# A change to a kernel

A Trainium2 kernel in raw Bass. Each change is traced through the code before it is run; then its result is given, and at the end why.

## The inputs

From the reference program:

~~~python
kernel_name = 'mk_gnn_preln_d1_gnn_r8_954763'
_drawn_inputs = setup_inputs
def setup_inputs(seed: int=0):
    np.random.seed(seed)
    _w = jnp.asarray
    def _rec_inputs():
        import jax
        import jax.numpy as jnp
        _gk = jax.random.key(seed)
        x = -0.000202 + 1 * jax.random.normal(jax.random.fold_in(_gk, 1), (12500, 128), jnp.float32)
        src = jax.random.randint(jax.random.fold_in(_gk, 2), (400000,), 0, 12500, jnp.int32)
        dst = jax.random.randint(jax.random.fold_in(_gk, 3), (400000,), 0, 12500, jnp.int32)
        _o = jnp.argsort(dst, stable=True)
        src = src[_o]
        dst = dst[_o]
        return (x, src, dst)
    x, src, dst = _rec_inputs()
    def _L0_gnn_setup():
        import jax, jax.numpy as jnp
        import numpy as np
        N_NODES = 6250
        N_EDGES = 100000
        DIM = 128
        BN_EPS = 1e-05
        key = jax.random.key(seed)
        ks = jax.random.split(key, 12)
        d = DIM
        s = 1.0 / np.sqrt(d)
        x = jax.random.normal(ks[0], (N_NODES, d), dtype=jnp.float32)
        edge_index = jax.random.randint(ks[1], (2, N_EDGES), 0, N_NODES, dtype=jnp.int64)
        W_msg = jax.random.uniform(ks[2], (d, d), jnp.float32, -s, s)
        b_msg = jax.random.uniform(ks[3], (d,), jnp.float32, -s, s)
        sa = 1.0 / np.sqrt(2 * d)
        W_att = jax.random.uniform(ks[4], (2 * d, 1), jnp.float32, -sa, sa)
        b_att = jax.random.uniform(ks[5], (1,), jnp.float32, -sa, sa)
        W_ih = jax.random.uniform(ks[6], (3 * d, d), jnp.float32, -s, s)
        b_ih = jax.random.uniform(ks[7], (3 * d,), jnp.float32, -s, s)
        W_hh = jax.random.uniform(ks[8], (3 * d, d), jnp.float32, -s, s)
        b_hh = jax.random.uniform(ks[9], (3 * d,), jnp.float32, -s, s)
        gamma = jnp.ones((d,), jnp.float32)
        beta = jnp.zeros((d,), jnp.float32)
        return {'x': x, 'edge_index': edge_index, 'W_msg': W_msg, 'b_msg': b_msg, 'W_att': W_att, 'b_att': b_att, 'W_ih': W_ih, 'b_ih': b_ih, 'W_hh': W_hh, 'b_hh': b_hh, 'gamma': gamma, 'beta': beta}
    _L0_gnn_all = _L0_gnn_setup()
    _L0_gnn_in = {k: v for k, v in _L0_gnn_all.items() if k in ('W_msg', 'b_msg', 'W_att', 'b_att', 'W_ih', 'b_ih', 'W_hh', 'b_hh', 'gamma', 'beta')}
    del _L0_gnn_all
    return {'x': x, 'src': src, 'dst': dst, 'L0_gnn_W_msg': _L0_gnn_in['W_msg'], 'L0_gnn_b_msg': _L0_gnn_in['b_msg'], 'L0_gnn_W_att': _L0_gnn_in['W_att'], 'L0_gnn_b_att': _L0_gnn_in['b_att'], 'L0_gnn_W_ih': _L0_gnn_in['W_ih'], 'L0_gnn_b_ih': _L0_gnn_in['b_ih'], 'L0_gnn_W_hh': _L0_gnn_in['W_hh'], 'L0_gnn_b_hh': _L0_gnn_in['b_hh'], 'L0_gnn_gamma': _L0_gnn_in['gamma'], 'L0_gnn_beta': _L0_gnn_in['beta']}
def setup_inputs(seed=0):
    import zlib
    import numpy as np
    out = dict(_drawn_inputs(seed))
    spreads = {'L0_gnn_gamma': (1.0, 0.2), 'L0_gnn_beta': (0.0, 0.1)}
    factors = {'L0_gnn_b_ih': 4.688, 'L0_gnn_b_hh': 4.889}
    for name, (base, spread) in spreads.items():
        noise = np.random.default_rng([zlib.crc32(name.encode()), seed]).standard_normal(out[name].shape)
        drawn = base * np.exp(spread * noise) if base else spread * noise
        out[name] = jnp.asarray(drawn.astype(out[name].dtype))
    for name, factor in factors.items():
        out[name] = (out[name] * factor).astype(out[name].dtype)
    return out
~~~

## The kernel

This version passes the check below. Parts that the changes do not touch are left out, as marked.

~~~python
from contextlib import ExitStack
import concourse.bass as bass
from concourse import mybir
F32 = mybir.dt.float32
BF16 = mybir.dt.bfloat16
I32 = mybir.dt.int32
U32 = mybir.dt.uint32
ALU = mybir.AluOpType
ACT = mybir.ActivationFunctionType
AX_X = mybir.AxisListType.X
ENGINE = mybir.EngineType
P = 128
CHUNK = 512
TPC = CHUNK // P
EPS = 1e-5
UNITS = 44
TILES_U = 40
GROUP = 10
GROUPS_U = TILES_U // GROUP
WIN = 64
BLOCKS = UNITS - 1
PAIR = 2
PAIRS_B = P // PAIR
BATCH = 8
BEATS = PAIRS_B // BATCH
PER_BEAT = TILES_U // BEATS
PARTS = 32
PARTS_AT = 3
DENSE_AT = 8
GRU_AT = (2, 14, 26)
RZ_AT = (8, 20, 32)
U_AT = (9, 21, 33)
N_AT = (13, 25, 37)
NEW_AT = (14, 26, 38)
ROWS_RING = 10
GATES_RING = 8
STEP = 80
BOUNDED = "node ids: 0 to the number of nodes by their definition, then held at the first dense node"
def slices_of(part, total):
    more = total % PARTS
    first = part * (total // PARTS) + min(part, more)
    return range(first, first + total // PARTS + (part < more))
def up(n, m):
    return -(-n // m) * m
def tiles_of(width):
    return [(j, min(P, width - j * P)) for j in range(-(-width // P))]
def wait_reuse(engine, semaphore, times):
    if not (isinstance(times, int) and times <= 0):
        engine.wait_ge(semaphore, times)
def gnn_program(nc, x, src, dst, W_msg, b_msg, W_att, b_att, W_ih, b_ih, W_hh, b_hh, gamma, beta, out):
    NODES, D = x.shape
    EDGES = src.shape[0]
    assert D == P and EDGES % P == 0
    TILES = EDGES // P
    ROW = D + 1
    WIDE = D + 2
    HI = -(-NODES // P)
    CHUNKS = -(-NODES // CHUNK)
    LAST = NODES - (CHUNKS - 1) * CHUNK
    D0 = NODES - BLOCKS * P
    SPARSE = UNITS * TILES_U
    GROUPS = UNITS * GROUPS_U
    GEDGES = GROUP * P
    GROWS = GROUPS // 2
    STEPS = -(-D0 // STEP)
    LAST_STEP = D0 - (STEPS - 1) * STEP
    GRU_UNITS = UNITS - 2
    KEYS = 2 * HI
    QCOLS = up(BLOCKS * PAIRS_B, 2 * P) // P
    QHALF = QCOLS // 2
    QTILES = QCOLS * P
    COARSE = next(r for r in range(30, 0, -1) if TILES % r == 0)
    FINE = TILES // COARSE
    assert TILES % 2 == 1 and SPARSE < TILES and FINE <= P and GROWS <= P and HI <= P and 5 * GROWS <= 512 and KEYS <= 256
    assert DENSE_AT + PARTS == TILES_U and UNITS % 2 == 0 and GROUPS_U % 2 == 0 and STEPS > 2 * GRU_UNITS and TILES_U % GATES_RING == TILES_U % ROWS_RING == 0
    table = nc.dram_tensor("node_table", (NODES, ROW), F32, kind="Internal").ap()
    hT_dram = nc.dram_tensor("hT_spill", (P, NODES), F32, kind="Internal").ap()
    b_dram = nc.dram_tensor("dst_scores", (HI * P,), F32, kind="Internal").ap()
    tile_starts = nc.dram_tensor("tile_starts", (COARSE, FINE), I32, kind="Internal").ap()
    idx_dram = nc.dram_tensor("sparse_src", (P, SPARSE), U32, kind="Internal").ap()
    rel_dram = nc.dram_tensor("sparse_dst", (P, SPARSE), F32, kind="Internal").ap()
    lo_dram = nc.dram_tensor("dense_lo", (P, QTILES), BF16, kind="Internal").ap()
    key_dram = nc.dram_tensor("dense_key", (P, 2 * QTILES), BF16, kind="Internal").ap()
    hn_dram = nc.dram_tensor("dense_new", (P, BLOCKS * P), F32, kind="Internal").ap()
    slow_agg = nc.dram_tensor("slow_agg", (NODES, D), F32, kind="Internal").ap()
    b_row = b_dram.rearrange("(o n) -> o n", o=1)
    b_col = b_dram.rearrange("(n o) -> n o", o=1)
    def width_of(c):
        return LAST if c == CHUNKS - 1 else CHUNK
    with ExitStack() as ctx:
        def sb(name, shape, dt=F32):
            return ctx.enter_context(nc.sbuf_tensor(name, shape, dt))
        def sem(name):
            return ctx.enter_context(nc.semaphore(name))
        def sems(name, n):
            return [sem(f"{name}{i}") for i in range(n)]
        AGG_W = up(D0 + WIN, 4)
        A_W = HI * P
        A1_AT, A0_AT = AGG_W, AGG_W + A_W
        M_AT = A0_AT + A_W
        big = sb("big", [P, M_AT + HI * WIDE])
        def part(at, width, rows=P):
            return big[0:rows, at:at + width]
        agg = part(0, AGG_W)
        a_buf = [part(A0_AT, A_W).rearrange("p (h d) -> p h d", d=P), part(A1_AT, A_W).rearrange("p (h d) -> p h d", d=P)]
        m_all = part(M_AT, HI * WIDE).rearrange("p (h d) -> p h d", d=WIDE)
        spot = [A1_AT]
        def place(width, rows=P):
            spot[0] += width
            return part(spot[0] - width, width, rows)
# ... lines 111 to 124 left out
        his = [place(QHALF * P) for _ in range(2)]
        b_turned = big[0:HI, A0_AT:A0_AT + P]
        assert spot[0] <= M_AT
        spot[0] = 0
# ... lines 129 to 147 left out
        X_AT = up(NODES, P)
        x_again = part(X_AT, HI * P).rearrange("p (t d) -> p t d", d=P)
        X_EARLY = (A0_AT - X_AT) // (4 * P)
        X_QUADS = (HI - 1) // 4
        X_DMAS = X_QUADS + HI - 4 * X_QUADS
        assert X_AT + HI * P <= M_AT and X_AT >= A1_AT
        spot[0] = M_AT
        s_row = place(ROW)
        s_score = place(1)
        s_agg = place(P)
        s_att = place(1)
        s_msg = place(P)
        s_same = place(P)
        s_dstrow_i = place(P).bitcast(I32)
        s_dstrow = place(P)
        s_edge_i = place(2).bitcast(I32)
        s_edge = place(2)
        s_idx = place(2).bitcast(U32)
        s_new = place(P)
        s_zero = place(P)
        s_nodes = place(P)
        s_h = place(P)
        ones_end = place(P)
        ident_end = place(P)
        small = sb("small", [P, 12])
        eps, b_rz, gamma_c, beta_c = small[:, 0:1], small[:, 1:3], small[:, 3:4], small[:, 4:5]
        bad_row, bn_mv, bn = small[:, 5:6], small[:, 6:8], small[:, 8:12]
        lane = sb("lane", [P, WIN])
        lane_lo = sb("lane_lo", [P, P, 2], BF16)
        lane_key = sb("lane_key", [P, KEYS], BF16)
        gates = sb("gates", [P, 6, P])
        b_gates = sb("b_gates", [P, 6])
        group_at = sb("group_at", [1, GROUPS], I32)
        bad = sb("bad", [P, 5])
        bad_all = sb("bad_all", [1, 1], I32)
        set_idx = sb("set_idx", [P, 2, TILES_U], U32)
        set_rel = sb("set_rel", [P, 2, TILES_U])
        set_lo = sb("set_lo", [P, 2, PAIRS_B], BF16)
        set_key = sb("set_key", [P, 2, 2 * PAIRS_B], BF16)
        set_score = sb("set_score", [P, 2, P])
        set_win = sb("set_win", [P, 2, GROUPS_U, WIN])
        row_ring = sb("row_ring", [P, ROWS_RING, ROW])
        gate_ring = sb("gate_ring", [P, GATES_RING, WIN])
        lo_hot = sb("lo_hot", [P, 2, BATCH // 2, P, 2], BF16)
        key_hot = sb("key_hot", [P, 2, HI, BATCH, 2], BF16)
        h_blk = sb("h_blk", [P, 2, P])
        n_blk = sb("n_blk", [P, P])
        z_blk = sb("z_blk", [P, P])
        agg_blk = sb("agg_blk", [P, P])
        bn_all = sb("bn_all", [P, BLOCKS + STEPS, 6])
        ps = ctx.enter_context(nc.psum_tensor("ps", [P, 8, 512], F32))
        AM_BANK, SP_BANK, GRU_BANK = 4, 5, 7
        def ps_rows(b, j):
            return ps[:, 2 + 2 * b + j // 2, (j % 2) * 256:(j % 2) * 256 + WIDE]
        def ps_pairs(q, j):
            return ps[:, 2 * (q % 2) + j // 2, (j % 2) * 256:(j % 2) * 256 + KEYS].rearrange("p (h w) -> p h w", w=2)
        def ps_quad(q):
            return ps[:, 2 * (q % 2):2 * (q % 2) + 2, :].rearrange("p b (t k) -> p (b t) k", t=2)[:, :, 0:KEYS].rearrange(
                "p t (h w) -> p h t w", w=2)
        def gru_sums(w):
            return [ps[:, GRU_BANK, g * P:g * P + w] for g in range(4)]
        table_consts = sem("table_consts")
        gru_consts = sem("gru_consts")
        consts_made = sem("consts_made")
        waits_passed = sem("waits_passed")
        search_loaded = sem("search_loaded")
        sparse_loaded = sem("sparse_loaded")
        bases_loaded = sem("bases_loaded")
        x_loaded = sems("x_loaded", 4)
        stats_done = sem("stats_done")
        mv_done = sem("mv_done")
        std_done = sem("std_done")
        rstd_done = sem("rstd_done")
        z_done = sem("z_done")
        z_turned = sem("z_turned")
        h_done = sem("h_done")
        rows_summed = sem("rows_summed")
        rows_done = sem("rows_done")
        table_stored = sem("table_stored")
        h_stored = sems("h_stored", 2)
        line = sem("dve_line")
# ... lines 229 to 256 left out
        groups_added = sem("groups_added")
        hots_ready = sem("hots_ready")
        pairs_built = sem("pairs_built")
        pairs_kept = sem("pairs_kept")
# ... lines 261 to 305 left out
        def if_slow(eng, engine):
            eng.wait_ge(bad_known, 1)
            _, (total,) = nc.values_load_multi_w_load_instructions(
                bad_all[0:1, 0:1], engines=[engine], min_val=0, max_val=EDGES,
                skip_runtime_bounds_check_because="a count of windows: 0 to their number")
            register = eng.alloc_register(f"slow_{engine.name}")
            eng.reg_mov(register, total)
            return eng.If_ne(register, 0)
        def group_bases(first, n, engine):
            _, values = nc.values_load_multi_w_load_instructions(
                group_at[0:1, bass.ds(first, n)], engines=[engine], min_val=0, max_val=D0,
                skip_runtime_bounds_check_because=BOUNDED)
            return list(values)
        def set_ready(engine, p, par):
            last = isinstance(p, int) and 2 * p + par == BLOCKS
            engine.wait_ge(set_loaded[par], 16 * 8 * p + 16 * (6 if last else 8))
        def h_ready(engine, p, par, m):
            engine.wait_ge(h_loaded[(par + m) % 2], 16 * (3 * (p - 1) + (3 * par + m) // 2 + 1))
        def gru_at(p, par, m):
            u = 2 * p + par
            return 3 * (u - 2) + m
        def nodes_of(p, par, m):
            u = 2 * p + par
            if m == 0:
                return D0 + (u - 2) * P, P
            return (2 * (u - 2) + m - 1) * STEP, STEP
        def all_slow_tiles(eng, slow_tile):
            slow_tile(0, 0)
            slow_tile(0, 1)
            with eng.Fori(1, TILES // 2) as q:
                slow_tile(q, 0)
                slow_tile(q, 1)
            slow_tile(TILES // 2, 0)
        block = ctx.enter_context(nc.Block())
        @block.sync
        def _(sp):
            def load_x(c):
                wait_reuse(sp, z_done, c - 3)
                if width_of(c) == CHUNK:
                    sp.dma_start(xbuf[:, c % 4, :, :], x[c * CHUNK:(c + 1) * CHUNK, :].rearrange("(t p) d -> p t d", p=P)
                                 ).then_inc(x_loaded[c % 4], 16)
                else:
                    for j, n in tiles_of(LAST):
                        sp.dma_start(xbuf[0:n, c % 4, j, :], x[c * CHUNK + j * P:c * CHUNK + j * P + n, :]
                                     ).then_inc(x_loaded[c % 4], 16)
            def store_h(c):
                sp.wait_ge(h_done, c + 1)
                sp.dma_start(hT_dram[:, c * CHUNK:c * CHUNK + width_of(c)], hbuf[:, c % 2, 0:width_of(c)]
                             ).then_inc(h_stored[c % 2], 16)
            def store_rows(c):
                sp.wait_ge(rows_done, c + 1)
                if width_of(c) == CHUNK:
                    sp.dma_start(table[c * CHUNK:(c + 1) * CHUNK, :].rearrange("(t p) d -> p t d", p=P),
                                 m_all[:, c * TPC:(c + 1) * TPC, 0:ROW]).then_inc(table_stored, 16)
                else:
                    for j, n in tiles_of(LAST):
                        sp.dma_start(table[c * CHUNK + j * P:c * CHUNK + j * P + n, :],
                                     m_all[0:n, c * TPC + j, 0:ROW]).then_inc(table_stored, 16)
            load_x(0)
            with nc.allow_non_contiguous_dma(reason="one destination per tile of edges"):
                sp.dma_start(coarse.bitcast(I32), dst.rearrange("(o r e) -> o r e", o=1, r=COARSE)[:, :, 0].broadcast_to((P, COARSE))
                             ).then_inc(search_loaded, 16)
                sp.dma_start(tile_starts, dst.rearrange("(r f e) -> r f e", f=FINE, e=P)[:, :, 0]
# ... lines 369 to 373 left out
            sp.dma_start(w_table[:, ROW:WIDE], W_att[D:2 * D, :]).then_inc(table_consts, 16)
            sp.dma_start(b_table[:, 0:D], b_msg.rearrange("(o d) -> o d", o=1).broadcast_to((P, D))
                         ).then_inc(table_consts, 16)
            sp.dma_start(b_table[:, ROW:WIDE], b_att.rearrange("(o d) -> o d", o=1).broadcast_to((P, 1))
                         ).then_inc(table_consts, 16)
            load_x(3)
# ... lines 380 to 409 left out
            def store_dense(half):
                sp.wait_ge(edges_kept, 14 + 6 * half)
                cols = slice(half * QHALF * P, (half + 1) * QHALF * P)
                sp.dma_start(lo_dram[:, cols], lo_out[half].bitcast(BF16)).then_inc(dense_stored, 16)
                cols = slice(2 * half * QHALF * P, 2 * (half + 1) * QHALF * P)
                sp.dma_start(key_dram[:, cols], key_out[half].bitcast(BF16)).then_inc(dense_stored, 16)
# ... lines 416 to 419 left out
            sp.wait_ge(scores_stored, 16)
            sp.dma_start(set_score[:, 1, :], b_row[:, D0:D0 + P].broadcast_to((P, P))).then_inc(first_score, 16)
            sp.wait_ge(sparse_stored, 32)
            sp.wait_ge(dense_stored, 64)
            sp.wait_ge(bases_made, 1)
            def load_set(p, par):
# ... lines 426 to 429 left out
                if not known or u < BLOCKS:
                    sp.dma_start(set_lo[:, par, :], lo_dram[:, bass.ds(u * PAIRS_B, PAIRS_B)]
                                 ).then_inc(set_loaded[par], 16)
                    sp.dma_start(set_key[:, par, :], key_dram[:, bass.ds(u * 2 * PAIRS_B, 2 * PAIRS_B)]
                                 ).then_inc(set_loaded[par], 16)
                for g, base in enumerate(group_bases(u * GROUPS_U, GROUPS_U, ENGINE.SP)):
                    sp.dma_start(set_win[:, par, g, :], b_row[:, bass.ds(base, WIN)].broadcast_to((P, WIN))
                                 ).then_inc(set_loaded[par], 16)
                if not known or u < BLOCKS - 1:
                    sp.dma_start(set_score[:, par, :], b_row[:, bass.ds(u * P + (D0 + P), P)].broadcast_to((P, P))
                                 ).then_inc(score_loaded[par], 16)
            def load_h(p, par, m):
                at, w = nodes_of(p, par, m)
                sp.dma_start(h_blk[:, (par + m) % 2, 0:w], hT_dram[:, bass.ds(at, w)]
                             ).then_inc(h_loaded[(par + m) % 2], 16)
            def next_set(p, par):
                u = 2 * p + par
                wait_reuse(sp, tiles_summed, u * TILES_U)
                sp.sem_inc(waits_passed, 1)
                wait_reuse(sp, pairs_built, u * (2 * BEATS))
                sp.sem_inc(waits_passed, 1)
                if not isinstance(u, int) or u + 1 < BLOCKS - 1:
                    sp.wait_ge(gates_dense, u + 1)
                sp.sem_inc(waits_passed, 1)
                load_set(*((p, 1) if par == 0 else (p + 1, 0)))
            def store_new(p, par):
                u = 2 * p + par
                sp.wait_ge(new_done, gru_at(p, par, 0) + 1)
                sp.sem_inc(waits_passed, 1)
                sp.dma_start(hn_dram[:, bass.ds((u - 2) * P, P)], h_blk[:, par, :]).then_inc(new_stored, 16)
                sp.wait_ge(new_stored, (u - 1) * 16)
                sp.sem_inc(waits_passed, 1)
# ... lines 462 to 490 left out
            def load_x_quad(t):
                sp.dma_start(x_again[:, t:t + 4, :], x[t * P:(t + 4) * P, :].rearrange("(t p) d -> p t d", p=P)
                             ).then_inc(x_back, 16)
# ... lines 494 to 512 left out
            with if_slow(sp, ENGINE.SP):
                sp.wait_ge(new_back, 16)
                sp.wait_ge(slow_zeroed, 1)
                for t in range(HI):
                    n = min(P, NODES - t * P)
                    sp.dma_start(slow_agg[t * P:t * P + n, :], s_zero[0:n, :]).then_inc(slow_cleared, 16)
                sp.wait_ge(slow_cleared, 16 * HI)
                def slow_tile(q, par):
                    t = 2 * q + par
                    wait_reuse(sp, slow_scattered[1 - par], (q + par) * 16)
                    sp.sem_inc(waits_passed, 1)
                    sp.dma_start(s_edge_i[:, 0:1], src[bass.ds(t * P, P)].rearrange("(e o) -> e o", o=1)
                                 ).then_inc(slow_src[par], 16)
                    sp.dma_start(s_edge_i[:, 1:2], dst[bass.ds(t * P, P)].rearrange("(e o) -> e o", o=1)
                                 ).then_inc(slow_dst[par], 16)
                    sp.dma_start(s_dstrow_i, dst[bass.ds(t * P, P)].rearrange("(o e) -> o e", o=1).broadcast_to((P, P))
                                 ).then_inc(slow_dsts[par], 16)
# ... lines 530 to 532 left out
                def slow_step(k, at, w, dense):
                    wait_reuse(sp, slow_new, k)
                    sp.sem_inc(waits_passed, 1)
                    if dense is not None:
                        wait_reuse(sp, slow_stored, dense * 16)
                        sp.sem_inc(waits_passed, 1)
                    sp.dma_start(s_nodes[0:w, :], slow_agg[bass.ds(at, w), :]).then_inc(slow_nodes, 16)
                    sp.dma_start(s_h[:, 0:w], hT_dram[:, bass.ds(at, w)]).then_inc(slow_nodes, 16)
                    if dense is not None:
                        sp.wait_ge(slow_new, k + 1)
                        sp.sem_inc(waits_passed, 1)
                        sp.dma_start(hn_dram[:, bass.ds(dense * P, P)], s_h).then_inc(slow_stored, 16)
# ... lines 545 to 565 left out
        def _(pool):
# ... lines 567 to 570 left out
            nc.gpsimd.iota(q_at, [[PAIR * P, QCOLS]], base=D0, channel_multiplier=PAIR,
                           allow_small_or_imprecise_dtypes=True).then_inc(consts_made, 1)
            nc.gpsimd.iota(lane[:, :], [[1, WIN]], base=0, channel_multiplier=0,
                           allow_small_or_imprecise_dtypes=True).then_inc(consts_made, 1)
            nc.gpsimd.iota(lane_lo[:, :, :], [[1, P], [0, 2]], base=0, channel_multiplier=0,
                           allow_small_or_imprecise_dtypes=True).then_inc(consts_made, 1)
            nc.gpsimd.iota(lane_key[:, :], [[1, KEYS]], base=0, channel_multiplier=0,
                           allow_small_or_imprecise_dtypes=True).then_inc(consts_made, 1)
            nc.gpsimd.memset(m_all[:, HI - 1, :], 0.0).then_inc(consts_made, 1)
            pool.wait_ge(consts_made, 9)
            nc.gpsimd.affine_select(out=ident, in_=ones, compare_op=ALU.is_equal, fill=0.0, base=0,
                                    pattern=[[1, P]], channel_multiplier=-1).then_inc(consts_made, 1)
            def found(c):
                return bass.IndirectOffsetOnAxis(ap=q_idx.bitcast(U32)[:, c:c + 1], axis=0)
            def half_of(buffers, half, width):
                return buffers[half].bitcast(I32)[:, 0:QHALF * width].rearrange("p (c e) -> p c e", e=width)
# ... lines 587 to 608 left out
            def gather(par, i):
                nc.gpsimd.indirect_dma_start(
                    row_ring[:, i % ROWS_RING, :], None, table,
                    bass.IndirectOffsetOnAxis(ap=set_idx[:, par, i:i + 1], axis=0)).then_inc(gathered[i % ROWS_RING], 16)
            def unit(p, par):
                u = 2 * p + par
                set_ready(pool, p, par)
                for i in range(TILES_U):
                    wait_reuse(pool, tiles_summed, u * TILES_U + (i + 1 - ROWS_RING))
                    gather(par, i)
# ... lines 619 to 631 left out
            with if_slow(pool, ENGINE.Pool):
                pool.wait_ge(slow_cleared, 16 * HI)
                def slow_tile(q, par):
                    def edge(i):
                        return bass.IndirectOffsetOnAxis(ap=s_idx[:, i:i + 1], axis=0)
                    pool.wait_ge(slow_idx, 2 * q + (par + 1))
                    pool.sem_inc(waits_passed, 1)
                    nc.gpsimd.indirect_dma_start(s_row, None, table, edge(0)).then_inc(slow_rows[par], 16)
                    nc.gpsimd.indirect_dma_start(s_score, None, b_col, edge(1)).then_inc(slow_scores[par], 16)
                    nc.gpsimd.indirect_dma_start(s_agg, None, slow_agg, edge(1)).then_inc(slow_aggs[par], 16)
                    pool.wait_ge(slow_made, 2 * q + (par + 1))
                    pool.sem_inc(waits_passed, 1)
                    nc.gpsimd.indirect_dma_start(slow_agg, edge(1), s_new, None).then_inc(slow_scattered[par], 16)
                all_slow_tiles(pool, slow_tile)
        @block.scalar
        def _(act):
            def keep_edges(e):
# ... lines 649 to 655 left out
                elif e < 20:
# ... lines 657 to 661 left out
                    else:
                        nc.scalar.copy(key_out[half].bitcast(BF16).rearrange("e (t w) -> e t w", w=2)[:, cols, :],
                                       ps[:, bank, 0:n * P].unsqueeze(2).broadcast_to((P, n * P, 2))).then_inc(edges_kept, 1)
                elif e < 22:
                    g = 3 * (e - 20)
                    nc.scalar.copy(gates[:, g:g + 3, :], ps[:, bank, 0:3 * P].rearrange("p (g d) -> p g d", d=P)
                                   ).then_inc(edges_kept, 1)
                else:
                    act.wait_ge(sparse_stored, 32)
                    nc.scalar.copy(b_turned, ps[0:HI, bank, 0:P]).then_inc(edges_kept, 1)
            def cast_lo(half):
                act.wait_ge(lo_made, half + 1)
                nc.scalar.copy(near[half], near[half].bitcast(I32)).then_inc(lo_cast, 1)
# ... lines 675 to 700 left out
            def gate(p, par, i):
                u = 2 * p + par
                slot = i % GATES_RING
                wait_reuse(act, tiles_summed, u * TILES_U + (i + 1 - GATES_RING))
                act.wait_ge(gathered[i % ROWS_RING], (u * (TILES_U // ROWS_RING) + (i // ROWS_RING + 1)) * 16)
                nc.scalar.activation(gate_ring[:, slot, :], set_win[:, par, i // GROUP, :], ACT.Sigmoid,
                                     bias=row_ring[:, i % ROWS_RING, D:ROW]).then_inc(gates_ready, 1)
            def dense_gate(par, h, score):
                return nc.scalar.activation(a_buf[par][:, h, :], set_score[:, score, :], ACT.Sigmoid,
                                            bias=m_all[:, h, D:ROW])
            def gru_rz(k, w):
                act.wait_ge(gru_summed, k + 1)
                wait_reuse(act, new_done, k)
                nc.scalar.activation(n_blk[:, 0:w], gru_sums(w)[0], ACT.Sigmoid, bias=b_rz[:, 0:1])
                nc.scalar.activation(z_blk[:, 0:w], gru_sums(w)[1], ACT.Sigmoid, bias=b_rz[:, 1:2]).then_inc(rz_done, 1)
            def gru_n(k, w):
                act.wait_ge(u_done, k + 1)
                nc.scalar.activation(n_blk[:, 0:w], n_blk[:, 0:w], ACT.Tanh, bias=b_gates[:, 2:3]).then_inc(n_done, 1)
            def unit(p, par):
# ... lines 720 to 724 left out
                for s in range(TILES_U):
                    gate(p, par, s)
                    if ahead and s >= DENSE_AT:
# ... lines 728 to 730 left out
                        if not known or u:
                            act.wait_ge(block_parts, (u - 1) * PARTS + (part + 1))
                        for h in slices_of(part, HI):
                            last = dense_gate(1 - par, h, par)
                        if part == PARTS - 1:
# ... lines 736 to 742 left out
            act.wait_ge(first_score, 16)
            for h in range(HI):
                last = dense_gate(0, h, 1)
            last.then_inc(gates_dense, 1)
# ... lines 747 to 760 left out
                def slow_tile(q, par):
                    act.wait_ge(slow_rows[par], q * 16 + 16)
                    act.wait_ge(slow_scores[par], q * 16 + 16)
                    nc.scalar.activation(s_att, s_row[:, D:ROW], ACT.Sigmoid, bias=s_score).then_inc(slow_att, 1)
                all_slow_tiles(act, slow_tile)
                def slow_step(k, w):
                    act.wait_ge(slow_sums, k + 1)
                    nc.scalar.activation(n_blk[:, 0:w], gru_sums(w)[0], ACT.Sigmoid, bias=b_rz[:, 0:1])
                    nc.scalar.activation(z_blk[:, 0:w], gru_sums(w)[1], ACT.Sigmoid, bias=b_rz[:, 1:2]
                                         ).then_inc(slow_rz, 1)
                    act.wait_ge(slow_u, k + 1)
                    nc.scalar.activation(n_blk[:, 0:w], n_blk[:, 0:w], ACT.Tanh, bias=b_gates[:, 2:3]).then_inc(slow_n, 1)
# ... lines 773 to 788 left out
        def _(dve):
            made = [0]
            def link(ins):
                made[0] += 1
                ins.then_inc(line, 1)
                dve.wait_ge(line, made[0])
            def at(row, width):
                return row.unsqueeze(2).broadcast_to((P, row.shape[1], width))
            def find_rows():
                dve.wait_ge(search_loaded, 32)
                below = cmps[0][:, 0:QCOLS * COARSE].rearrange("p (c r) -> p c r", r=COARSE)
                link(nc.vector.tensor_tensor(below, coarse.bitcast(I32).unsqueeze(1).broadcast_to((P, QCOLS, COARSE)),
                                             at(q_at, COARSE), ALU.is_lt))
                link(nc.vector.tensor_reduce(q_cnt, below, AX_X, ALU.add))
                link(nc.vector.tensor_scalar(q_row, q_cnt, -1.0, 0.0, ALU.add, ALU.max))
                nc.vector.tensor_copy(q_idx.bitcast(U32), q_row).then_inc(rows_found, 1)
            def count_below(half, rows, width):
                cols = slice(half * QHALF, (half + 1) * QHALF)
                below = cmps[half][:, 0:QHALF * width].rearrange("p (c e) -> p c e", e=width)
                link(nc.vector.tensor_tensor(below, rows.bitcast(I32)[:, 0:QHALF * width].rearrange("p (c e) -> p c e", e=width),
                                             at(q_at[:, cols], width), ALU.is_lt))
                link(nc.vector.tensor_reduce(q_cnt[:, cols], below, AX_X, ALU.add))
                return cols
            def find_tiles(half):
                dve.wait_ge(near_gathered[half], 16 * QHALF)
                cols = count_below(half, near[half], FINE)
                link(nc.vector.tensor_scalar(q_tmp[:, cols], q_cnt[:, cols], -1.0, 0.0, ALU.add, ALU.max))
                link(nc.vector.scalar_tensor_tensor(out=q_tile[:, cols], in0=q_row[:, cols], scalar=float(FINE),
                                                    in1=q_tmp[:, cols], op0=ALU.mult, op1=ALU.add))
                nc.vector.tensor_copy(q_idx.bitcast(U32)[:, cols], q_tile[:, cols]).then_inc(tiles_found, 1)
            def find_firsts(half):
                dve.wait_ge(tile_gathered[half], 16 * QHALF)
                cols = count_below(half, wins[half], P)
                link(nc.vector.scalar_tensor_tensor(out=q_first[:, cols], in0=q_tile[:, cols], scalar=float(P),
                                                    in1=q_cnt[:, cols], op0=ALU.mult, op1=ALU.add))
                nc.vector.tensor_scalar(q_idx.bitcast(U32)[:, cols], q_first[:, cols], float(EDGES - P), None, ALU.min
                                        ).then_inc(firsts_found, 1)
# ... lines 826 to 844 left out
            def sparse_windows():
# ... lines 846 to 848 left out
                rows = dst_rows.bitcast(I32).rearrange("g (c e) -> g c e", c=2)
                first, last, late = (n_blk[0:GROWS, 2 * i:2 * i + 2] for i in range(3))
                nc.vector.tensor_scalar(first, rows[:, :, 0], float(D0), None, ALU.min)
                link(nc.vector.tensor_scalar(last, rows[:, :, GEDGES - 1], float(D0 - 1), None, ALU.min))
                link(nc.vector.tensor_tensor(last, last, first, ALU.subtract))
                link(nc.vector.tensor_scalar(late, last, float(WIN), None, ALU.is_ge))
                nc.vector.tensor_reduce(bad[0:GROWS, 2:3], late, AX_X, ALU.add)
                for c in range(2):
                    last = nc.vector.tensor_scalar(dst_rows[:, c * GEDGES:(c + 1) * GEDGES], rows[:, c, :],
                                                   first[:, c:c + 1], None, ALU.subtract)
                last.then_inc(rel_made, 1)
                done, early = n_blk[0:1, 8:8 + GRU_UNITS], n_blk[0:1, 64:64 + GRU_UNITS]
# ... lines 861 to 867 left out
            for c in range(CHUNKS + 3):
# ... lines 869 to 889 left out
                if 0 <= c - 3 < CHUNKS:
                    d, r = c - 3, (c - 3) % 2
                    dve.wait_ge(rows_summed, d + 1)
                    if width_of(d) == CHUNK:
                        for half in range(2):
                            last = nc.vector.tensor_tensor(
                                m_all[:, d * TPC + 2 * half:d * TPC + 2 * half + 2, :],
                                ps[:, 2 + 2 * r + half, :].rearrange("p (t d) -> p t d", t=2)[:, :, 0:WIDE],
                                b_table.unsqueeze(1).broadcast_to((P, 2, WIDE)), ALU.add)
                    else:
                        for j, n in tiles_of(LAST):
                            last = nc.vector.tensor_tensor(m_all[0:n, d * TPC + j, :], ps_rows(r, j)[0:n, :],
                                                           b_table[0:n, :], ALU.add)
                    last.then_inc(rows_done, 1)
                if c == 1:
                    dve.wait_ge(table_consts, 16 * 5)
                    find_rows()
                if c == 4:
                    sparse_windows()
                if c in (6, 8):
                    find_tiles((c - 6) // 2)
                if c in (10, 12):
                    find_firsts((c - 10) // 2)
                if c == 18:
                    make_keys(0)
            make_keys(1)
            dve.wait_ge(line, made[0])
            nc.vector.tensor_reduce(bad_row[:, :], bad[:, :], AX_X, ALU.add).then_inc(bad_counted, 1)
            dve.wait_ge(gru_consts, 16 * 10)
            nc.vector.tensor_tensor(b_rz[:, :], b_gates[:, 0:2], b_gates[:, 3:5], ALU.add).then_inc(b_rz_made, 1)
            dve.wait_ge(bad_summed, 1)
            nc.vector.tensor_copy(bad_all[:, :], ps[0:1, 7, 0:1]).then_inc(bad_known, 1)
            dve.wait_ge(edges_kept, 22)
            dve.wait_ge(dense_stored, 64)
            link(nc.vector.memset(agg, 0.0))
            def lo_hots(b, s, first):
                nc.vector.tensor_tensor(
                    lo_hot[:, b, :, :, :], lane_lo[:, :, :].unsqueeze(1).broadcast_to((P, BATCH // 2, P, 2)),
                    set_lo[:, s, first:first + BATCH].rearrange("p (j w) -> p j w", w=2).unsqueeze(2).broadcast_to(
                        (P, BATCH // 2, P, 2)), ALU.is_equal)
            def key_hots(b, s, first):
                nc.vector.tensor_tensor(
                    key_hot[:, b, :, :, :],
                    lane_key[:, :].rearrange("p (h w) -> p h w", w=2).unsqueeze(2).broadcast_to((P, HI, BATCH, 2)),
                    set_key[:, s, first:first + 2 * BATCH].rearrange("p (j w) -> p j w", w=2).unsqueeze(1).broadcast_to(
                        (P, HI, BATCH, 2)), ALU.is_equal).then_inc(hots_ready, 1)
            def hots_lo_of(p, par, beat):
                u = 2 * p + par
                known = isinstance(u, int)
                nxt = beat == BEATS - 1
                s = 1 - par if nxt else par
                b = (beat + 1) % 2
                first = 0 if nxt else (beat + 1) * BATCH
                wait_reuse(dve, pairs_built, u * (2 * BEATS) + 2 * beat)
                lo_hots(b, s, first)
            def hots_key_of(p, par, beat):
                nxt = beat == BEATS - 1
                s = 1 - par if nxt else par
                b = (beat + 1) % 2
                first = 0 if nxt else (beat + 1) * 2 * BATCH
                key_hots(b, s, first)
            def mask(p, par, i):
                u = 2 * p + par
                dve.wait_ge(gates_ready, u * TILES_U + (i + 1))
                hot = gate_ring[:, i % GATES_RING, :]
                nc.vector.scalar_tensor_tensor(out=hot, in0=lane[:, :], scalar=set_rel[:, par, i:i + 1], in1=hot,
                                               op0=ALU.is_equal, op1=ALU.mult).then_inc(masks_ready, 1)
            def add_group(g, slot, base):
                dve.wait_ge(tiles_summed, g * GROUP + GROUP)
                wait_reuse(dve, groups_added, g)
                window = agg[:, bass.ds(base, WIN)]
                nc.vector.tensor_tensor(window, ps[:, SP_BANK + slot % 2, 0:WIN], window, ALU.add).then_inc(groups_added, 1)
            def keep_pairs(p, par, q):
                u = 2 * p + par
                if q == 0:
                    dve.wait_ge(gates_dense, u + 1)
                dve.wait_ge(pairs_built, u * (2 * BEATS) + (q + 1))
                a = a_buf[par][:, :, q * BATCH:(q + 1) * BATCH].rearrange("p h (t w) -> p h t w", w=2)
                nc.vector.tensor_tensor(a, ps_quad(q), a, ALU.mult).then_inc(pairs_kept, 1)
            def keep_block(b):
                dve.wait_ge(block_parts, b * PARTS + PARTS)
                wait_reuse(dve, gru_summed, b * 3 - 2)
                nc.vector.tensor_copy(agg_blk[:, :], ps[:, AM_BANK, 0:P]).then_inc(block_kept, 1)
            def gru_u(k, w):
                dve.wait_ge(rz_done, k + 1)
                t = n_blk[:, 0:w]
                nc.vector.scalar_tensor_tensor(out=t, in0=gru_sums(w)[3], scalar=b_gates[:, 5:6], in1=t,
                                               op0=ALU.add, op1=ALU.mult).then_inc(gru_line, 1)
                dve.wait_ge(gru_line, k * 4 + 1)
                nc.vector.tensor_tensor(t, gru_sums(w)[2], t, ALU.add).then_inc(u_done, 1)
            def gru_new(k, b, w, new, entry):
                dve.wait_ge(n_done, k + 1)
                h = h_blk[:, b, 0:w]
                nc.vector.tensor_tensor(h, h, n_blk[:, 0:w], ALU.subtract).then_inc(gru_line, 1)
                dve.wait_ge(gru_line, k * 4 + 2)
                nc.vector.tensor_tensor(h, z_blk[:, 0:w], h, ALU.mult).then_inc(gru_line, 1)
                dve.wait_ge(gru_line, k * 4 + 3)
                nc.vector.tensor_tensor(new, n_blk[:, 0:w], h, ALU.add).then_inc(gru_line, 1)
                dve.wait_ge(gru_line, k * 4 + 4)
                nc.vector.bn_stats(bn_all[:, bass.ds(entry, 1), :].rearrange("p o s -> p (o s)"), new
                                   ).then_inc(new_done, 1)
            def gru_new_at(p, par, m):
                u = 2 * p + par
                nodes, w = nodes_of(p, par, m)
                if m == 0:
                    gru_new(gru_at(p, par, m), par, w, h_blk[:, par, :], u - 2)
                else:
                    gru_new(gru_at(p, par, m), (par + m) % 2, w, agg[:, bass.ds(nodes, w)], (u - 2) * 2 + (BLOCKS + m - 1))
# ... lines 998 to 1052 left out
            with if_slow(dve, ENGINE.DVE):
                nc.vector.memset(s_zero, 0.0).then_inc(slow_zeroed, 1)
                def slow_tile(q, par):
# ... lines 1056 to 1062 left out
                    nc.vector.tensor_copy(s_idx, s_edge).then_inc(slow_idx, 1)
                    nc.vector.tensor_scalar(s_same, s_dstrow, s_edge[:, 1:2], None, ALU.is_equal)
                    dve.wait_ge(slow_att, t + 1)
                    nc.vector.tensor_scalar(s_msg, s_row[:, 0:D], s_att, None, ALU.mult).then_inc(slow_msg, 1)
# ... lines 1067 to 1107 left out
            for c in range(CHUNKS):
# ... lines 1109 to 1116 left out
                last.then_inc(o_done, 1)
        @block.tensor
        def _(pe):
            def turn_edges(e):
                bank = 6 + e % 2
                wait_reuse(pe, edges_kept, e - 1)
                if e < 8:
# ... lines 1124 to 1126 left out
                    for i in range(5):
                        at = c * GEDGES + (j + i) * P
                        last = nc.tensor.transpose(ps[:, bank, i * GROWS:(i + 1) * GROWS], rows[:, at:at + P],
                                                   ident[0:GROWS, 0:GROWS])
                elif e < 20:
# ... lines 1132 to 1135 left out
                    for i in range(min(4, QHALF - 4 * g)):
                        last = nc.tensor.transpose(ps[:, bank, i * P:(i + 1) * P],
                                                   rows[:, (4 * g + i) * P:(4 * g + i + 1) * P], ident[:, :])
                elif e < 22:
                    pe.wait_ge(gru_consts, 16 * 10)
                    for i in range(3):
                        last = nc.tensor.transpose(ps[:, bank, i * P:(i + 1) * P], gates_nat[:, 3 * (e - 20) + i, :],
                                                   ident[:, :])
                else:
                    pe.wait_ge(rows_done, CHUNKS)
                    last = nc.tensor.transpose(ps[0:HI, bank, 0:P], m_all[:, :, ROW], ident[:, :])
                last.then_inc(edges_turned, 1)
            pe.wait_ge(consts_made, 10)
            for c in range(CHUNKS + 2):
                if 0 <= c - 1 < CHUNKS:
# ... lines 1151 to 1153 left out
                    for j, n in tiles_of(width_of(d)):
                        last = nc.tensor.transpose(ps[:, r, j * P:j * P + n], zbuf[0:n, r, j, :], ident[0:n, 0:n])
                    last.then_inc(z_turned, 1)
                if 0 <= c - 2 < CHUNKS:
                    d, r = c - 2, (c - 2) % 2
                    if d == 0:
                        pe.wait_ge(table_consts, 16 * 5)
                    pe.wait_ge(h_done, d + 1)
                    wait_reuse(pe, rows_done, d - 1)
                    for j, n in tiles_of(width_of(d)):
                        last = nc.tensor.matmul(ps_rows(r, j)[0:n, :], hbuf[:, r, j * P:j * P + n], w_table,
                                                start=True, stop=True)
                    last.then_inc(rows_summed, 1)
                if 5 <= c < 13:
                    turn_edges(c - 5)
                if 20 <= c < 26:
                    turn_edges(c - 12)
            for e in range(14, 23):
                turn_edges(e)
            pe.wait_ge(bad_counted, 1)
            pe.wait_ge(edges_kept, 23)
            nc.tensor.matmul(ps[:, 7, 0:1], ones, bad_row[:, :], start=True, stop=True).then_inc(bad_summed, 1)
            pe.wait_ge(bad_known, 1)
            pe.wait_ge(b_rz_made, 1)
            def scatter(p, par, i):
                u = 2 * p + par
                pe.wait_ge(masks_ready, u * TILES_U + (i + 1))
                if i % GROUP == 0:
                    wait_reuse(pe, groups_added, u * GROUPS_U + (i // GROUP - 1))
                nc.tensor.matmul(ps[:, SP_BANK + i // GROUP % 2, 0:WIN], row_ring[:, i % ROWS_RING, 0:D],
                                 gate_ring[:, i % GATES_RING, :], start=i % GROUP == 0, stop=i % GROUP == GROUP - 1
                                 ).then_inc(tiles_summed, 1)
            def build(p, par, q):
                u = 2 * p + par
                b = q // 2 % 2
                pe.wait_ge(hots_ready, u * BEATS + (q // 2 + 1))
                wait_reuse(pe, pairs_kept, u * (2 * BEATS) + (q - 1))
                for j in range(4):
                    t = 4 * (q % 2) + j
                    last = nc.tensor.matmul(ps_pairs(q, j), lo_hot[:, b, t // 2, :, t % 2], key_hot[:, b, :, t, :],
                                            start=True, stop=True)
                last.then_inc(pairs_built, 1)
            def block_part(par, h):
                return nc.tensor.matmul(ps[:, AM_BANK, 0:P], m_all[:, h, 0:D], a_buf[1 - par][:, h, :],
                                        start=h == 0, stop=h == HI - 1)
            def gru_sum(total, w, a, h):
                *rz_sums, i_n, h_n = total
                for g, both in enumerate(rz_sums):
                    nc.tensor.matmul(both, gates[:, 3 + g, :], h, start=True, stop=False)
                    nc.tensor.matmul(both, gates[:, g, :], a, start=False, stop=True)
                nc.tensor.matmul(h_n, gates[:, 5, :], h, start=True, stop=True)
                return nc.tensor.matmul(i_n, gates[:, 2, :], a, start=True, stop=True)
            def gru(p, par, m):
                u, k = 2 * p + par, gru_at(p, par, m)
                nodes, w = nodes_of(p, par, m)
                h_ready(pe, p, par, m)
                wait_reuse(pe, u_done, k)
                if m == 0:
                    pe.wait_ge(block_kept, u - 1)
                    a = agg_blk[:, :]
                else:
                    pe.wait_ge(groups_added, u * GROUPS_U)
                    a = agg[:, bass.ds(nodes, w)]
                gru_sum(gru_sums(w), w, a, h_blk[:, (par + m) % 2, 0:w]).then_inc(gru_summed, 1)
            def unit(p, par):
                u = 2 * p + par
                known = isinstance(u, int)
                builds = not known or u < BLOCKS
                sums = not known or u >= 1
                for s in range(TILES_U):
                    scatter(p, par, s)
                    if builds and s % PER_BEAT in (0, 2):
                        build(p, par, 2 * (s // PER_BEAT) + (s % PER_BEAT) // 2)
                    if sums and s == PARTS_AT:
                        pe.wait_ge(pairs_kept, u * (2 * BEATS))
                        wait_reuse(pe, block_kept, u - 1)
                    if sums and PARTS_AT <= s < PARTS_AT + PARTS:
                        for h in slices_of(s - PARTS_AT, HI):
                            last = block_part(par, h)
                        last.then_inc(block_parts, 1)
# ... lines 1234 to 1256 left out
            with if_slow(pe, ENGINE.PE):
                def slow_tile(q, par):
                    pe.wait_ge(slow_msg, 2 * q + (par + 1))
                    nc.tensor.matmul(ps[:, SP_BANK, 0:P], s_same, s_msg, start=True, stop=True).then_inc(slow_summed, 1)
                all_slow_tiles(pe, slow_tile)
                def slow_step(k, w):
                    pe.wait_ge(slow_nodes, 32 * k + 32)
                    nc.tensor.transpose(ps[:, SP_BANK, 0:w], s_nodes[0:w, :], ident_end[0:w, 0:w]).then_inc(slow_turned, 1)
                    pe.wait_ge(slow_kept, k + 1)
                    gru_sum(gru_sums(w), w, agg_blk[:, 0:w], s_h[:, 0:w]).then_inc(slow_sums, 1)
# ... lines 1267 to 1272 left out
            for c in range(CHUNKS):
                pe.wait_ge(y_done, c + 1)
                wait_reuse(pe, o_done, c - 3)
                for j, n in tiles_of(width_of(c)):
                    at = c * CHUNK + j * P
                    last = nc.tensor.transpose(ps[0:n, c % 4, j * P:(j + 1) * P], big[:, at:at + n], ident_end)
                last.then_inc(y_turned, 1)
_INS = ['x', 'src', 'dst', 'L0_gnn_W_msg', 'L0_gnn_b_msg', 'L0_gnn_W_att', 'L0_gnn_b_att', 'L0_gnn_W_ih',
        'L0_gnn_b_ih', 'L0_gnn_W_hh', 'L0_gnn_b_hh', 'L0_gnn_gamma', 'L0_gnn_beta']
def kernel(**inputs):
# ... lines 1283 to 1288 left out
    for name in _INS:
        a = _np.ascontiguousarray(inputs[name])
        arrays[f"in_{name}_dram"] = a
        args.append(nc.dram_tensor(f"in_{name}_dram", a.shape, _mybir.dt.from_np(a.dtype), kind="ExternalInput").ap())
    shape = inputs['x'].shape
    args.append(nc.dram_tensor("out_0_dram", shape, _mybir.dt.float32, kind="ExternalOutput").ap())
# ... lines 1295 to 1298 left out
~~~

## The check

Each version is built for the chip and then run in the instruction-level simulator with its race detector on. The run must end, and the outputs must be finite and agree with the reference within bounds. A version can fail by a data race, a semaphore race, a deadlock, NaN or inf, wrong values, a read of memory that it has not written, or a refusal by the build. The simulator fills memory that was never written with NaN and refuses most reads of bytes that still belong to an earlier tile. The race detector takes semaphore waits and drains, with what follows from them, as order. Queue order serves between TensorE's matmuls and transposes, except in the row-tile case below; on another engine it does not order a compute instruction's write after an earlier compute instruction's read, whatever the distance. It also counts as data races, when nothing orders them, two engines on one PSUM bank and 32-partition quadrant, reads included; two matmuls from different row tiles of one tiling mode into one bank and quadrant; and two Pool instructions in which different Q7 cores both read or both write the same 16 partitions, the cores being counted from each operand's start partition. A wait on an engine's compute instruction covers its earlier compute instructions. Most reads of SBUF or PSUM bytes last written under another tensor's name are refused, padding included.

## Change 1, to the kernel above

~~~diff
--- before.py
+++ after.py
@@ -1190,8 +1190,10 @@
                 wait_reuse(pe, pairs_kept, u * (2 * BEATS) + (q - 1))
                 for j in range(4):
                     t = 4 * (q % 2) + j
-                    last = nc.tensor.matmul(ps_pairs(q, j), lo_hot[:, b, t // 2, :, t % 2], key_hot[:, b, :, t, :],
-                                            start=True, stop=True)
+                    for w in range(2):
+                        last = nc.tensor.matmul(ps_pairs(q, j)[:, :, w], lo_hot[64 * w:64 * w + 64, b, t // 2, :, t % 2],
+                                                key_hot[64 * w:64 * w + 64, b, :, t, w],
+                                                start=True, stop=True, tile_position=(64 * w, 0))
                 last.then_inc(pairs_built, 1)
             def block_part(par, h):
                 return nc.tensor.matmul(ps[:, AM_BANK, 0:P], m_all[:, h, 0:D], a_buf[1 - par][:, h, :],
~~~

### Trace

1. The diff has one hunk, in `build`. One full-height matmul per `j` becomes two, for `w` in 0 and 1. Each reads 64 partitions (`64 * w:64 * w + 64`) of `lo_hot` and `key_hot`, with `tile_position=(64 * w, 0)`. It writes `ps_pairs(q, j)[:, :, w]`. The touched PSUM banks are `2 * (q % 2) + j // 2`, that is 0 to 3. The semaphores are `hots_ready` and `pairs_kept` (waits) and `pairs_built` (increment, on `last`). No buffer or name is added.

2. Shapes come first. NODES = 12500, so HI = 98 and KEYS = 196. `ps_pairs(q, j)` is `[128, 98, 2]`, starting at float 0 or 256 of a bank; 256 + 196 = 452, inside 512. Each half writes 98 floats at step 2. The stationary operand is 64 partitions by 128 columns at step 2, and the moving operand is 64 by 98. Both start at partition 0 or 64, which agrees with the row of `tile_position`, and the output starts at partition 0, which agrees with column 0. Both operands are bf16 and the output is fp32. No printed fact makes these operands illegal.

3. Are the operands written before the read? `lo_hots` and then `key_hots` write all 128 partitions, and the second increments `hots_ready`. `pe.wait_ge(hots_ready, u * BEATS + (q // 2 + 1))` precedes the loop: for u = 0, q = 0 the value is 1; for q = 7 it is 4; for q = 15 it is 8. A wait on an engine's compute instruction covers its earlier compute instructions, so `lo_hot` is covered too. Closed.

4. Does `pairs_built` still count correctly? `last.then_inc(pairs_built, 1)` sits after both loops, so it fires once per `build`, 16 times a unit as before. The increment is on j = 3, w = 1. `keep_pairs` waits for `u * (2 * BEATS) + (q + 1)`, so no count is lost and no deadlock follows from the change.

5. Does the increment on the last matmul cover the others? The Trainium skill's tensor engine page says matmuls complete in program order even when packed in row tiles. The stated check also lets a wait on an engine's compute instruction cover its earlier compute instructions. The reader on the Vector engine is therefore ordered after the writes.

6. What orders the two halves against each other? For q = 0, j = 0, w = 0 the matmul runs in rows 0-63 and writes bank 0, partitions 0-127, floats 0, 2, ..., 194. Next, w = 1 runs in rows 64-127 and writes bank 0, the same four quadrants, floats 1, 3, ..., 195. Both are 64-row, 128-column tiles, so they belong to one tiling mode and are different row tiles. No wait stands between them; the only waits are above the `j` loop. The columns differ, but the Trainium skill's PSUM page says two TensorE writes from different row tiles into one bank and quadrant collide, with software left to order them. Queue order does not serve in this check across row tiles of one tiling mode that write one bank and quadrant.

7. Does it recur? At j = 0, w = 1 and j = 1, w = 0, the write at floats 256 and up is also in bank 0 from the other row tile. For j = 2, 3 the bank is 1. For q = 1 the banks are 2 and 3; at q = 15 they are 2 and 3 again. Every trip has the pair, from the first `build` on, whatever the data. The `pairs_kept` wait orders the beats against the reader, not the halves inside a beat.

8. Do neighbouring matmuls add anything? `scatter` writes bank 5 or 6, and `block_part` writes bank 4, so neither shares banks 0-3. Each half has `start=True`, which clears bits and not data, and nothing accumulates there. Column coverage is complete over w = 0 and 1, so `ps_quad` reads no unwritten float.

9. Are the values the same? Originally each output column summed all 128 partitions. Now even keys sum only edges in partitions 0-63, and odd keys only edges in 64-127. `PAIR = 2` and KEYS = 2 * HI suggest that the key carries the node of the pair, though `make_keys` is left out. About 32 edges per node (400000 / 12500) in a sorted window put most of the second node's edges below partition 64, where the w = 1 half does not look. Nothing printed places the second node's edges at 64 and above, so wrong aggregates are likely too.

10. Weighing: the row-tile conflict on bank 0 is certain at the first `build` and independent of timing and data. The wrong sums would show only at the output comparison, later. Operand legality closed in step 2 and counts in step 4. The forecast is a data race: a PSUM bank conflict between the two row tiles, first at q = 0, j = 0.

Verdict before the run: it fails with a data race (chance of passing: 2 in 100).

### Result

The version failed with a data race.

~~~text
PsumBankConflict: PSUM bank conflict (core 0): PE WRITE(ps) and the earlier PE WRITE(ps) both use PSUM bank 0, partitions 0-31, and nothing orders them: the earlier instruction is PE instruction #290 and engine PE is only synchronized with PE instructions through #288. PSUM collision: two Tensor Engine matmuls from different row tiles (stationary operands at SBUF partitions 0 and 64, tiling mode 64x128) write the same PSUM bank quadrant (partitions 0-127 and 0-127) without ordering. The PE array runs different row tiles of one tiling mode concurrently; on trn2 this is NRT error 1004 (PSUM_COLLISION) at 4 or more fp32 columns per matmul and silently wrong sums at 1-2 columns.
Prior Instruction I-32665 :  PE Matmult wait:S[hots_ready]>=1 out=[dt.float32@ps_set:[[4096, 128], [2, 98]]] in=[dt.bfloat16@key_hot_set:[[3136, 64], [16, 98]], dt.bfloat16@lo_hot_set:[[2048, 64], [2, 128]]] start_tensor_calc=True stop_tensor_calc=True tile_size=(64, 128) tile_position=(0, 0) 
Current Instruction I-32666 :  PE Matmult out=[dt.float32@ps_set+1:[[4096, 128], [2, 98]]] in=[dt.bfloat16@key_hot_set+200705:[[3136, 64], [16, 98]], dt.bfloat16@lo_hot_set+131072:[[2048, 64], [2, 128]]] start_tensor_calc=True stop_tensor_calc=True tile_size=(64, 128) tile_position=(64, 0) 
~~~

## Why change 1 failed

Another version passed the same check. Against the failing version:

~~~diff
--- before.py
+++ after.py
@@ -189,7 +189,7 @@
         row_ring = sb("row_ring", [P, ROWS_RING, ROW])
         gate_ring = sb("gate_ring", [P, GATES_RING, WIN])
         lo_hot = sb("lo_hot", [P, 2, BATCH // 2, P, 2], BF16)
-        key_hot = sb("key_hot", [P, 2, HI, BATCH, 2], BF16)
+        key_hot = sb("key_hot", [P, 2, BATCH, HI, 2], BF16)
         h_blk = sb("h_blk", [P, 2, P])
         n_blk = sb("n_blk", [P, P])
         z_blk = sb("z_blk", [P, P])
@@ -930,9 +930,9 @@
             def key_hots(b, s, first):
                 nc.vector.tensor_tensor(
                     key_hot[:, b, :, :, :],
-                    lane_key[:, :].rearrange("p (h w) -> p h w", w=2).unsqueeze(2).broadcast_to((P, HI, BATCH, 2)),
-                    set_key[:, s, first:first + 2 * BATCH].rearrange("p (j w) -> p j w", w=2).unsqueeze(1).broadcast_to(
-                        (P, HI, BATCH, 2)), ALU.is_equal).then_inc(hots_ready, 1)
+                    lane_key[:, :].rearrange("p (h w) -> p h w", w=2).unsqueeze(1).broadcast_to((P, BATCH, HI, 2)),
+                    set_key[:, s, first:first + 2 * BATCH].rearrange("p (j w) -> p j w", w=2).unsqueeze(2).broadcast_to(
+                        (P, BATCH, HI, 2)), ALU.is_equal).then_inc(hots_ready, 1)
             def hots_lo_of(p, par, beat):
                 u = 2 * p + par
                 known = isinstance(u, int)
@@ -1190,10 +1190,8 @@
                 wait_reuse(pe, pairs_kept, u * (2 * BEATS) + (q - 1))
                 for j in range(4):
                     t = 4 * (q % 2) + j
-                    for w in range(2):
-                        last = nc.tensor.matmul(ps_pairs(q, j)[:, :, w], lo_hot[64 * w:64 * w + 64, b, t // 2, :, t % 2],
-                                                key_hot[64 * w:64 * w + 64, b, :, t, w],
-                                                start=True, stop=True, tile_position=(64 * w, 0))
+                    last = nc.tensor.matmul(ps_pairs(q, j), lo_hot[:, b, t // 2, :, t % 2], key_hot[:, b, t, :, :],
+                                            start=True, stop=True)
                 last.then_inc(pairs_built, 1)
             def block_part(par, h):
                 return nc.tensor.matmul(ps[:, AM_BANK, 0:P], m_all[:, h, 0:D], a_buf[1 - par][:, h, :],
~~~

The message names PE I-32665 and I-32666, the `w` = 0 and `w` = 1 halves of `for w in range(2):` in `build`. Both wrote `ps_pairs(q, j)[:, :, w]`: `[2, 98]` from `ps_set` and from `ps_set+1`, so 98 even and 98 odd floats of PSUM bank 0 on all 128 partitions. Their operands sit at SBUF partitions 0 and 64 (`key_hot_set+200705` is 64 × 3136 + 1), giving `tile_position` (0, 0) and (64, 0) in one 64x128 mode. The first carries `hots_ready>=1`, the second no wait, and `pairs_kept` is awaited only above the `j` loop. Nothing orders the two, and disjoint columns do not help.

The rule is in the PSUM page and in the message: different row tiles may not write one bank and quadrant at once, and software must order them. The page gives error 1004 at 4 or more fp32 columns; each matmul here has 98, so a chip would be harmed too (not run).

The repair drops the `w` loop for one matmul with `lo_hot[:, b, t // 2, :, t % 2]` over all 128 partitions. That leaves a single row tile, a cure and not a silencing. It also restores the sum over 128 partitions for both key parities, which the split had cut to 64 each.

The trace in hindsight. The forecast was right. Step 6 decided it, with the very pair that the message prints: bank 0, floats 0 to 194 and 1 to 195, two row tiles, no wait between. The result settles that these operands passed the build as far as the simulator, the doubt of step 2. Step 3 rests partly on left-out lines, since the calls to `lo_hots` and `key_hots` in order are not printed; the message shows only the wait on `hots_ready`. Step 9 infers the meaning of a key without `make_keys`; its wrong sums were not run, as the race stopped the version first. The passing version does not have that second fault.

To carry over. When a full-height matmul is split into partition halves with different row positions, check that the halves write different PSUM banks or quadrants, or that a wait or an explicit drain orders them; interleaved columns of one bank do not separate them. Check also that each output still sums every partition it needs.
